# A change to a kernel

A Trainium2 kernel in Tile. Each change is traced through the code before it is run; then its result is given, and at the end why.

## The inputs

From the reference program:

~~~python
kernel_name = 'mk_adaln_d1_jaxref_r4_51b11c'
_drawn_inputs = setup_inputs
def setup_inputs(seed: int=0):
    np.random.seed(seed)
    _w = jnp.asarray
    def _L0_attn_setup():
        import jax, jax.numpy as jnp
        import numpy as np
        EMBED_DIM = 256
        NUM_HEADS = 16
        HEAD_DIM = EMBED_DIM // NUM_HEADS
        key = jax.random.key(seed)
        k1, k2, k3, k4 = jax.random.split(key, 4)
        B, S, D = (2, 512, EMBED_DIM)
        x = jax.random.normal(k1, (B, S, D), dtype=jnp.float32)
        xpos = jax.random.randint(k2, (B, S), 0, 512, dtype=jnp.int32)
        qkv_w = jax.random.normal(k3, (3 * D, D), dtype=jnp.float32) * D ** (-0.5)
        proj_w = jax.random.normal(k4, (D, D), dtype=jnp.float32) * D ** (-0.5)
        proj_b = jnp.zeros((D,), dtype=jnp.float32)
        return {'x': x, 'xpos': xpos, 'qkv_w': qkv_w, 'proj_w': proj_w, 'proj_b': proj_b}
    _L0_attn_in = _L0_attn_setup()
    def _L0_ffn_setup():
        import jax, jax.numpy as jnp
        import numpy as np
        B, T, D, H, R, N = (16, 256, 256, 64, 64, 8)
        key = jax.random.key(seed)
        ks = jax.random.split(key, 8)
        s = lambda k, shape, fan: jax.random.normal(k, shape, jnp.float32) / np.sqrt(fan)
        return {'x': jax.random.normal(ks[0], (B, T, D), jnp.float32), 'W_base': s(ks[1], (D, D), D), 'b_base': jnp.zeros((D,), jnp.float32), 'W_enc': s(ks[2], (N, D, H), D), 'b_enc': jnp.zeros((N, H), jnp.float32), 'W_dec': s(ks[3], (N, H, D), H), 'b_dec': jnp.zeros((N, D), jnp.float32), 'W_down': s(ks[4], (N, D, R), D), 'b_down': jnp.zeros((N, R), jnp.float32), 'W_up': s(ks[5], (N, R, D), R), 'b_up': jnp.zeros((N, D), jnp.float32), 'connected_idx': jnp.arange(N, dtype=jnp.int32)}
    _L0_ffn_in = _L0_ffn_setup()
    _L0_c = _w((lambda *s: np.random.randn(*s).astype(np.float32) * 0.05)(4, 256))
    _L0_wmod = _w((lambda *s: np.random.randn(*s).astype(np.float32) * 0.05)(256, 6 * 256) * 256 ** (-0.5))
    _d = {'L0_attn_x': _L0_attn_in['x'], 'L0_attn_xpos': _L0_attn_in['xpos'], 'L0_attn_qkv_w': _L0_attn_in['qkv_w'], 'L0_attn_proj_w': _L0_attn_in['proj_w'], 'L0_attn_proj_b': _L0_attn_in['proj_b'], 'L0_ffn_W_base': _L0_ffn_in['W_base'], 'L0_ffn_b_base': _L0_ffn_in['b_base'], 'L0_ffn_W_enc': _L0_ffn_in['W_enc'], 'L0_ffn_b_enc': _L0_ffn_in['b_enc'], 'L0_ffn_W_dec': _L0_ffn_in['W_dec'], 'L0_ffn_b_dec': _L0_ffn_in['b_dec'], 'L0_ffn_W_down': _L0_ffn_in['W_down'], 'L0_ffn_b_down': _L0_ffn_in['b_down'], 'L0_ffn_W_up': _L0_ffn_in['W_up'], 'L0_ffn_b_up': _L0_ffn_in['b_up'], 'L0_ffn_connected_idx': _L0_ffn_in['connected_idx'], 'L0_c': _L0_c, 'L0_wmod': _L0_wmod}
    _x0 = _d['L0_attn_x']
    _d['L0_attn_x'] = jax.random.normal(jax.random.fold_in(jax.random.key(seed), 1), (4, 1024, 256), dtype=_x0.dtype)
    del _x0
    return _d
def setup_inputs(seed=0):
    import zlib
    import numpy as np
    out = dict(_drawn_inputs(seed))
    spreads = {'L0_attn_proj_b': (0.0, 0.565),
     'L0_ffn_b_base': (0.0, 0.316),
     'L0_ffn_b_enc': (0.0, 0.1),
     'L0_ffn_b_dec': (0.0, 0.1),
     'L0_ffn_b_down': (0.0, 0.472),
     'L0_ffn_b_up': (0.0, 0.343)}
    factors = {'L0_attn_qkv_w': 2.818, 'L0_attn_proj_w': 2.766}
    for name, (base, spread) in spreads.items():
        noise = np.random.default_rng([zlib.crc32(name.encode()), seed]).standard_normal(out[name].shape)
        drawn = base * np.exp(spread * noise) if base else spread * noise
        out[name] = jnp.asarray(drawn.astype(out[name].dtype))
    for name, factor in factors.items():
        out[name] = (out[name] * factor).astype(out[name].dtype)
    return out
~~~

## The kernel

This version passes the check below. Parts that the changes do not touch are left out, as marked.

~~~python
from contextlib import ExitStack
import concourse.bass as bass
import concourse.tile as tile
from concourse import mybir
from concourse.masks import make_identity
from concourse._compat import with_exitstack
F32 = mybir.dt.float32
F32R = mybir.dt.float32r
I32 = mybir.dt.int32
U32 = mybir.dt.uint32
AF = mybir.ActivationFunctionType
ALU = mybir.AluOpType
AX = mybir.AxisListType
PSUM = bass.MemoryType.PSUM
P = 128
HD = 16
HG = 4
# ... lines 18 to 42 left out
):
    nc = tc.nc
    B, S, D = x.shape
    NE, _, FH = w_enc.shape
    R = w_down.shape[2]
    NT = S // P
    NC = D // P
    NG = D // (HG * HD)
    GC = P // (HG * HD)
    NPAIR = NE // 2
    SCALE = HD ** -0.5
    HALF = 512
    NH = S // HALF
    TH = HALF // P
    cst = ctx.enter_context(tc.tile_pool(name="cst", bufs=1))
    big = ctx.enter_context(tc.tile_pool(name="big", bufs=3, space=PSUM))
    accp = ctx.enter_context(tc.tile_pool(name="accp", bufs=1, space=PSUM))
    mscp = ctx.enter_context(tc.tile_pool(name="mscp", bufs=1, space=PSUM))
    def big_tile(shape, name):
        return big.tile(shape, F32, tag="big", name=name)
    def msc_tile(shape, name):
        return mscp.tile(shape, F32, tag="msc", name=name)
# ... lines 65 to 73 left out
    mean_w = cst.tile([P, P], F32, name="mean_w")
# ... lines 75 to 110 left out
    wdec = cst.tile([P, NPAIR, D], F32, name="wdec")
    fbias = cst.tile([P, NE * NC + NPAIR], F32, name="fbias")
    bdec_of = lambda e, c: fbias[:, e * NC + c : e * NC + c + 1]
    benc_of = lambda pr: fbias[:, NE * NC + pr : NE * NC + pr + 1]
# ... lines 115 to 124 left out
    with tc.tile_pool(name="stage", bufs=1) as stage:
# ... lines 126 to 159 left out
        for o in range(3 * NC):
            pt = big_tile([P, NC, P], f"pt_{o}")
# ... lines 162 to 178 left out
        for o in range(NC):
            pt = big_tile([P, NC, P], f"pp_{o}")
# ... lines 181 to 183 left out
        for b in range(B):
# ... lines 185 to 194 left out
            sg = stage.tile([P, 2, D], F32, tag="sg", name=f"sg_{b}", bufs=2)
            nc.vector.tensor_scalar(sg, pg, 0.0, 2.0, ALU.is_ge, ALU.mult)
            ab = stage.tile([P, 2, D], F32, tag="ab", name=f"ab_{b}", bufs=2)
            nc.vector.tensor_scalar_add(sg, sg, -1.0)
            nc.vector.tensor_tensor(ab, pg, sg, ALU.mult)
            nc.vector.scalar_tensor_tensor(ab, ab, 0.25, sg, ALU.max, ALU.mult)
            nc.sync.dma_start(gates[b].unsqueeze(0), ab[0:1])
        pf = big_tile([P, NE * NC + NPAIR], "pf")
        nc.tensor.transpose(pf, fb, ident[: NE * NC + NPAIR, : NE * NC + NPAIR])
        nc.vector.tensor_copy(fbias, pf)
        nc.vector.tensor_copy(connf, conn_i)
        neg = stage.tile([P, NE], F32, name="neg")
        nc.vector.tensor_scalar(neg, connf, 0.0, float(NE), ALU.is_lt, ALU.mult)
        nc.vector.tensor_tensor(connf, connf, neg, ALU.add)
        nc.vector.tensor_scalar(connf, connf, 0.0, float(NE - 1), ALU.max, ALU.min)
        upper = stage.tile([P, 1], F32, name="upper")
        nc.vector.tensor_scalar(upper, part_f, float(R), float(-R), ALU.is_ge, ALU.mult)
        part_r = cst.tile([P, 1], F32, name="part_r")
        nc.vector.tensor_tensor(part_r, part_f, upper, ALU.add)
    wp = ctx.enter_context(tc.tile_pool(name="wp", bufs=2))
    st = ctx.enter_context(tc.tile_pool(name="st", bufs=3))
    FULL = 0.86
    later = []
    def defer(steps, f):
        later.append([steps, f])
    def tick():
        for entry in list(later):
            entry[0] -= 1
            if entry[0] <= 0:
                later.remove(entry)
                entry[1]()
    spare = [0]
    def spare_tile(shape, name, two):
        spare[0] += 1
        if two and spare[0] % 2:
            return accp.tile(shape, F32, tag="acc", name=name)
        return msc_tile(shape, name)
    def norm_items(src_of, dst_of, shift, scale, b, half, name, last=False):
        s = {}
        def stats(t):
            if t == 0:
                s["mv"] = st.tile([P, TH, 2], F32, tag="mv", name=f"mv_{name}")
            bs = st.tile([P, 6], F32, tag="bs", name=f"bs_{name}_{t}")
            nc.vector.bn_stats(bs, src_of(t))
            nc.vector.bn_aggr(s["mv"][:, t, :], bs)
        def spread():
            ve = st.tile([P, TH], F32, tag="ve", name=f"ve_{name}")
            nc.vector.tensor_scalar_add(ve, s["mv"][:, :, 1], EPS)
            s["rstd"] = st.tile([P, TH], F32, tag="rstd", name=f"rstd_{name}")
            nc.gpsimd.tensor_tensor(s["rstd"], ve, neghalf, ALU.pow)
            s["xh"] = wp.tile([P, TH, D], F32, tag="half", name=f"xh_{name}", bufs=3)
        def centre(t):
            eng = nc.vector if last else nc.gpsimd
            eng.tensor_scalar(
                s["xh"][:, t, :],
                src_of(t),
                s["mv"][:, t, 0:1],
                s["rstd"][:, t : t + 1],
                ALU.subtract,
                ALU.mult,
            )
        def turn(c):
            pt = spare_tile([P, TH, P], f"ptn_{name}_{c}", last)
            for t in range(TH):
                nc.tensor.transpose(pt[:, t, :], s["xh"][:, t, c * P : (c + 1) * P], ident)
            nc.scalar.activation(
                dst_of()[:, c, half * HALF : (half + 1) * HALF],
                pt.rearrange("p t q -> p (t q)"),
                AF.Identity,
# ... lines 264 to 278 stand in the diff
                CA,
                b,
# ... lines 281 to 291 stand in the diff
        def part(n, which, h, c, s={}):
            hT = hT_of[b]
            key = (which, b, ch)
            hs = slice(h * HALF, (h + 1) * HALF)
            if c == 0:
                if h == 0:
                    full[key] = wp.tile(
                        [P, S], F32, tag=f"{which}full", name=f"{which}full_{b}_{ch}", bufs=1
                    )
                    split[key] = wp.tile(
                        [P, 2, S], F32R, tag=f"{which}hl", name=f"{which}hl_{b}_{ch}", bufs=1
                    )
                s[key, h] = msc_tile([P, HALF], f"p{which}_{b}_{ch}_{h}")
            pq = s[key, h]
            nc.tensor.matmul(
                pq,
                wqkv[:, c, n * D + ch * P : n * D + (ch + 1) * P],
                hT[:, c, hs],
                start=(c == 0),
                stop=(c == NC - 1),
            )
            if c == NC - 1:
                fu, hl = full[key], split[key]
                nc.scalar.copy(fu[:, hs], pq)
                nc.gpsimd.tensor_copy(hl[:, 0, hs], fu[:, hs])
                nc.gpsimd.tensor_tensor(
                    hl[:, 1, hs], fu[:, hs], hl[:, 0, hs].bitcast(F32), ALU.subtract
                )
        return [
            ("D", FULL, [lambda n=n, w=w, h=h, c=c: part(n, w, h, c) for c in range(NC)])
            for n, w in enumerate("qk")
            for h in range(NH)
        ]
    def v_all(b):
        def part(u, t, s={}):
            hT = hT_of[b]
            if t == 0:
                s[b, u] = msc_tile([P, 2, D], f"pvp_{b}_{u}")
            pv = s[b, u]
            t0 = (2 * u + t) * P
            for c in range(NC):
                nc.tensor.matmul(
                    pv[:, t, :],
                    hT[:, c, t0 : t0 + P],
                    wqkv[:, c, 2 * D : 3 * D],
                    start=(c == 0),
                    stop=(c == NC - 1),
                )
            if t == 1:
                for g in range(NG):
                    va = vaug[(b * NG + g) % NV]
                    nc.vector.tensor_copy(
                        va[:, 2 * u : 2 * u + 2, :, 0::2],
                        pv[:, :, g * HG * HD : (g + 1) * HG * HD].rearrange(
                            "p t (j e) -> p t j e", e=HD
                        ),
                    )
        return [("D", FULL, [lambda u=u, t=t: part(u, t) for t in range(2)]) for u in range(NT // 2)]
    duos = {}
    def expand(b, g, i):
        ch, r0 = g // GC, (g % GC) * HG * HD
        for which, order in (("q", (0, 0, 1, 1)), ("k", (0, 1, 0, 1))):
            hl = split[which, b, ch]
            t = wp.tile([P, S], F32R, tag=f"{which}64", name=f"{which}64_{b}_{g}_{i}", bufs=3)
            r = slice(r0 + 2 * i * HD, r0 + (2 * i + 2) * HD)
            for n, part in sorted(enumerate(order), key=lambda x: x[1]):
                nc.sync.dma_start(t[n::4, :].bitcast(F32), hl[r, part, :].bitcast(F32))
            duos[which, b, g, i] = t
    def strips(b, g):
        ch, r0 = g // GC, (g % GC) * HG * HD
        for which, tiles in (("k", ks), ("q", qs)):
            nc.sync.dma_start(
                tiles[(b * NG + g) % 2][0::2, :], full[which, b, ch][r0 : r0 + HG * HD, :]
            )
    aT_of = {}
    urgent = []
    def row_max(b, g):
        n = (b * NG + g) % 2
        mx = st.tile([P, NH, HG, NT], F32, tag="mx", name=f"mx_{b}_{g}", bufs=2)
        def to_row():
            pm = msc_tile([P, P], f"pmx_{b}_{g}")
            nc.tensor.transpose(pm, mpad[n], ident)
            mrow = st.tile([HG * NT, P], F32, tag="mrow", name=f"mrow_{b}_{g}", bufs=2)
            nc.vector.tensor_copy(mrow, pm[: HG * NT, :])
            nc.sync.dma_start(mdram[n].rearrange("j (t c) -> (j t) c", c=P), mrow)
            defer(1, lambda: nc.sync.dma_start(qs[n][1::STRIP, :], mdram[n]))
        for i in range(2):
            q, k = duos["q", b, g, i], duos["k", b, g, i]
            for qt in range(NT):
                for h in range(NH):
                    ps = big_tile([P, 2, HALF], f"ps_{b}_{g}_{qt}_{h}_{i}")
                    for a in range(2):
                        r = slice(a * DUO, (a + 1) * DUO)
                        nc.tensor.matmul(
                            ps[:, a, :],
                            q[r, qt * P : (qt + 1) * P],
                            k[r, h * HALF : (h + 1) * HALF],
# ... lines 389 to 391 left out
                    nc.vector.tensor_reduce(
                        mx[:, h, 2 * i : 2 * i + 2, qt], ps, AX.X, ALU.max, negate=True
                    )
                    if i == 1 and qt == NT - 1 and h == NH - 1:
                        nc.vector.tensor_tensor(
                            mpad[n][:, : HG * NT].rearrange("p (j t) -> p j t", t=NT),
                            mx[:, 0],
# ... lines 399 to 405 stand in the diff
        few = [GC * HG * HALF // P, P]
        rs = st.tile([P, few[0]], F32, tag="rs", name=f"rs_{b}_{ch}_{h}", bufs=2)
        nc.sync.dma_start(rs, sdram[n].rearrange("j (a c) -> (j a) c", c=few[0]))
        def flip():
            nc.vector.reciprocal(rs, rs)
            nc.sync.dma_start(rdram[n].rearrange("j (a c) -> (j a) c", c=few[0]), rs)
        def back():
            su = wp.tile([P, HALF], F32, tag="su", name=f"su_{b}_{ch}_{h}", bufs=1)
            nc.sync.dma_start(su, rdram[n].unsqueeze(1).to_broadcast([GC * HG, HD, HALF]))
            defer(1, lambda: scaled(b, ch, h, su))
        defer(1, flip)
        defer(2, back)
# ... lines 418 to 423 stand in the diff
        ch, r0 = g // GC, (g % GC) * HG * HD
        acc = {}
        def weigh(h, kt, es):
            if kt == 0:
                acc[h] = accp.tile([P, HALF], F32, tag="acc", name=f"pv_{b}_{g}_{h}")
            for j in range(HG):
                nc.tensor.matmul(
                    acc[h][j * STRIP : (j + 1) * STRIP, :],
                    va[:, kt, j, :],
                    es[j // 2][:, j % 2, :],
                    start=(kt == 0),
                    stop=(kt == NT - 1),
                )
            if kt == NT - 1:
                if b not in aT_of:
                    aT_of[b] = wp.tile([P, NC, S], F32, tag="aT", name=f"aT_{b}", bufs=2)
                ou = wp.tile([P, HALF], F32, tag="ou", name=f"ou_{b}_{g}_{h}", bufs=1)
# ... lines 441 to 450 stand in the diff
                r = slice(j * STRIP, (j + 1) * STRIP)
                nc.tensor.matmul(
                    pair[j // 2][:, j % 2, :],
                    k[r, kt * P : (kt + 1) * P],
                    q[r, h * HALF : (h + 1) * HALF],
                    start=True,
                    stop=True,
                )
            es = []
            for i in range(2):
                e = wp.tile([P, 2, HALF], F32, tag="es", name=f"es_{b}_{g}_{h}_{kt}_{i}", bufs=4)
                nc.scalar.activation(e, pair[i], AF.Exp, scale=SCALE)
                es.append(e)
            return lambda: weigh(h, kt, es)
# ... lines 465 to 470 stand in the diff
            for h in range(NH):
                nc.sync.dma_start(
                    s["x"][:, h * TH : (h + 1) * TH, :], src[:, h * TH : (h + 1) * TH, :]
                )
            s["gt"] = wp.tile([P, 2, D], F32, tag="gt", name=f"gt_{b}", bufs=1)
            nc.sync.dma_start(s["gt"], gates[b].partition_broadcast(P))
        def per_chunk(t):
            return t.unsqueeze(1).to_broadcast([P, NC, D])
        def gate_proj():
            ga = s["gt"][:, 0, :]
            s["wpg"] = wp.tile([P, NC, D], F32, tag="wg", name=f"wpg_{b}", bufs=1)
            nc.gpsimd.tensor_tensor(s["wpg"], wproj, per_chunk(ga), ALU.mult)
            s["gpb"] = wp.tile([P, D], F32, tag="gxb", name=f"gpb_{b}", bufs=1)
            nc.gpsimd.tensor_tensor(s["gpb"], ga, pb, ALU.mult)
        def biased(u, what):
            xs = s["x"][:, 2 * u : 2 * u + 2, :]
            nc.gpsimd.tensor_tensor(xs, xs, s[what].unsqueeze(1).to_broadcast([P, 2, D]), ALU.add)
        def project(u, t):
            if t == 0:
                s["po"] = spare_tile([P, 2, D], f"ppj_{b}_{u}", last)
            t0 = (2 * u + t) * P
            for c in range(NC):
                nc.tensor.matmul(
                    s["po"][:, t, :],
                    aT_of[b][:, c, t0 : t0 + P],
                    s["wpg"][:, c, :],
                    start=(c == 0),
                    stop=(c == NC - 1),
                )
            if t == 1:
                xs = s["x"][:, 2 * u : 2 * u + 2, :]
# ... lines 502 to 532 stand in the diff
                s["h2T"][:, c, hs],
                start=(c == 0),
# ... lines 535 to 553 stand in the diff
                two,
# ... lines 555 to 589 stand in the diff
            nc.vector.tensor_reduce(least, loss, AX.X, ALU.min)
            hit = small([P, NE], "hit")
            nc.vector.tensor_scalar(hit, loss, least, None, ALU.is_equal)
            cand = small([P, NE], "cand")
            nc.vector.scalar_tensor_tensor(cand, hit, -float(NE), iota_e, ALU.mult, ALU.add)
            first = small([P, 1], "first")
            nc.vector.tensor_reduce(first, cand, AX.X, ALU.min)
            one = small([P, NE], "one")
            nc.vector.scalar_tensor_tensor(one, cand, first, connf, ALU.is_equal, ALU.mult)
            adp = small([P, 1], "adp")
            nc.vector.tensor_reduce(adp, one, AX.X, ALU.add)
            def rows(what, mult, part, add=0.0):
                f = small([P, 1], f"{what}f")
                if part is not None:
                    nc.vector.tensor_scalar(f, adp, float(mult), part, ALU.mult, ALU.add)
                else:
                    nc.vector.tensor_scalar(f, adp, float(mult), None, ALU.mult)
                if add:
                    nc.vector.tensor_scalar_add(f, f, float(add))
# ... lines 609 to 611 left out
            def gather(dst, table, idx):
                n = table.shape[0]
# ... lines 614 to 620 left out
            s["wd"] = small([P, NC, R], "wd")
# ... lines 622 to 624 left out
            rr = rows("rr", R, part_r)
            s["bd"] = small([P, 1], "bd")
            gather(s["bd"], b_down.rearrange("n (r o) -> (n r) o", o=1), rr)
            s["wu"] = small([P, D], "wu")
# ... lines 629 to 638 stand in the diff
        def narrow(c):
            if c == 0:
                s["pmid"] = spare_tile([P, HALF], f"pmid_{b}", last)
            for h in range(NH):
                nc.tensor.matmul(
                    s["pmid"][h * R : (h + 1) * R, :],
                    s["wd"][:, c, :],
                    s["h2T"][:, c, h * HALF : (h + 1) * HALF],
                    start=(c == 0),
                    stop=(c == NC - 1),
                )
            if c == NC - 1:
                s["mid"] = wp.tile([P, HALF], F32, tag="mid", name=f"mid_{b}", bufs=1)
                nc.scalar.activation(s["mid"], s["pmid"], AF.Relu, bias=s["bd"])
        dst = out[b].rearrange("(t p) d -> p t d", p=P)
        def final(u, t):
            if t == 0:
                s["po"] = spare_tile([P, 2, D], f"pf_{b}_{u}", last)
            po = s["po"]
            t0 = (2 * u + t) * P
            r = slice(t0 // HALF * R, (t0 // HALF + 1) * R)
            for c in range(NC):
                nc.tensor.matmul(
                    po[:, t, :], s["h2T"][:, c, t0 : t0 + P], s["wbg"][:, c, :], start=(c == 0), stop=False
                )
            nc.tensor.matmul(
                po[:, t, :],
                s["mid"][r, t0 % HALF : t0 % HALF + P],
                s["wu"][r, :],
                start=False,
                stop=True,
            )
            if t == 1:
# ... lines 672 to 705 stand in the diff
                item = self.items[self.at]
                if item[0] == "at":
                    if step < item[1]:
                        return None
                elif item[0] == "wait":
                    self.until = step + item[1]
                elif item[0] == "need":
                    if item[1] not in done:
# ... lines 714 to 719 stand in the diff
            return None
    def all_of(*streams):
        while any(s.at < len(s.items) for s in streams):
# ... lines 723 to 728 stand in the diff
                        f()
                    break
    all_of(Stream(norm_first(0)))
    all_of(Stream(qk_chunk(0, 0)))
    for i in range(2):
        expand(0, 0, i)
    strips(0, 0)
    maxima = row_max(0, 0)
    ahead = Stream(v_all(0))
    for n in range(PAIRS):
        next(maxima)
        if n == PAIRS // 2:
            expand(0, 1, 0)
        if n % 8 == 7:
            item = ahead.head(0)
            ahead.at += 1
            for f in item[2]:
# ... lines 746 to 759 stand in the diff
    while later:
# ... lines 761 to 824 stand in the diff
                    credit -= cost
                    continue
# ... lines 827 to 852 stand in the diff
    "L0_attn_proj_w",
    "L0_attn_proj_b",
    "L0_ffn_W_base",
# ... lines 856 to 868 left out
def kernel(**inputs):
# ... lines 870 to 872 left out
    from concourse import mybir as _mybir
    from concourse.bass_utils import run_bass_kernel_spmd as _run
    nc = _bacc.Bacc("TRN2", target_bir_lowering=False, num_devices=1)
    arrays, args = {}, []
    for name in _INS:
        a = _np.ascontiguousarray(inputs[name])
        arrays[f"in_{name}_dram"] = a
        args.append(
            nc.dram_tensor(
                f"in_{name}_dram", a.shape, _mybir.dt.from_np(a.dtype), kind="ExternalInput"
            ).ap()
        )
    shape = tuple(inputs["L0_attn_x"].shape)
    args.append(nc.dram_tensor("out_0_dram", shape, F32, kind="ExternalOutput").ap())
# ... lines 887 to 890 left out
~~~

## The check

Each version is built for the chip and then run in the instruction-level simulator with its race detector on. The run must end, and the outputs must be finite and agree with the reference within bounds. A version can fail by a data race, a semaphore race, a deadlock, NaN or inf, wrong values, a read of memory that it has not written, or a refusal by the build. The simulator fills memory that was never written with NaN and refuses most reads of bytes that still belong to an earlier tile. Tile gives a tile its slot at its first write; tiles of one tag take their slots in the order in which the code first writes them, while other ready work may be reordered; a deadlock over slots is found when the kernel is built. The race detector takes semaphore waits and drains, with what follows from them, as order. Queue order serves between TensorE's matmuls and transposes, except in the row-tile case below; on another engine it does not order a compute instruction's write after an earlier compute instruction's read, whatever the distance. It also counts as data races, when nothing orders them, two engines on one PSUM bank and 32-partition quadrant, reads included; two matmuls from different row tiles of one tiling mode into one bank and quadrant; and two Pool instructions in which different Q7 cores both read or both write the same 16 partitions, the cores being counted from each operand's start partition. A wait on an engine's compute instruction covers its earlier compute instructions. Most reads of SBUF or PSUM bytes last written under another tensor's name are refused, padding included.

## Change 1, to the kernel above

~~~diff
--- before.py
+++ after.py
@@ -264,15 +264,17 @@
                 bias=modc[:, shift, c, b : b + 1],
                 scale=modc[:, scale, c, b : b + 1],
             )
-        first = [("X", lambda t=t: stats(t)) for t in range(TH)] + [("X", spread)]
-        first += [("X", lambda t=t: centre(t)) for t in range(TH)]
-        return first, [("D", 0.45, [lambda c=c: turn(c)]) for c in range(NC)]
+        items = [("X", lambda t=t: stats(t)) for t in range(TH)] + [("take", "half"), ("X", spread)]
+        items += [("X", lambda t=t: centre(t)) for t in range(TH)] + [("wait", 2)]
+        items += [("D", 0.45, [lambda c=c: turn(c)]) for c in range(NC)] + [("give", "half")]
+        return items
     hT_of = {}
     def norm_first(b):
         def alloc():
             hT_of[b] = wp.tile([P, NC, S], F32, tag="hT", name=f"hT_{b}", bufs=1)
-        n = [
-            norm_items(
+        items = [("X", alloc)]
+        for half in range(NH):
+            items += norm_items(
                 lambda t, half=half: x_in[b, (half * TH + t) // 2][:, t % 2, :],
                 lambda: hT_of[b],
                 SA,
@@ -281,11 +283,6 @@
                 half,
                 f"n1_{b}_{half}",
             )
-            for half in range(NH)
-        ]
-        items = [("X", alloc)]
-        for first, turns in n:
-            items += first + [("wait", 3)] + turns
         return items
     full, split = {}, {}
     def qk_chunk(b, ch):
@@ -399,7 +396,7 @@
                             mx[:, 1],
                             ALU.min,
                         )
-                        urgent.append(("D", 0.25, [to_row]))
+                        urgent.append(("D", 0.0, [to_row]))
                     yield
     def turned(b, ch, h):
         n = ch * NH + h
@@ -418,6 +415,13 @@
     def scaled(b, ch, h, su):
         part = aT_of[b][:, ch, h * HALF : (h + 1) * HALF]
         nc.gpsimd.tensor_tensor(part, part, su, ALU.mult)
+    last_su = []
+    def scaled_last():
+        for u in range(2):
+            cols = slice(u * HALF // 2, (u + 1) * HALF // 2)
+            nc.vector.reciprocal(last_su[0][:, cols], last_su[0][:, cols])
+            part = aT_of[B - 1][:, NC - 1, (NH - 1) * HALF :][:, cols]
+            nc.vector.tensor_tensor(part, part, last_su[0][:, cols], ALU.mult)
     def step_of(b, g):
         n = b * NG + g
         q, k, va = qs[n % 2], ks[n % 2], vaug[n % NV]
@@ -441,10 +445,16 @@
                 nc.scalar.copy(ou, acc[h])
                 to = slice(r0, r0 + HG * HD)
                 nc.sync.dma_start(aT_of[b][to, ch, h * HALF : (h + 1) * HALF], ou[0::2, :])
+                if (b, ch, h) == (B - 1, NC - 1, NH - 1):
+                    if not last_su:
+                        last_su.append(wp.tile([P, HALF], F32, tag="su", name="su_last", bufs=1))
+                    nc.sync.dma_start(last_su[0][to, :], ou[1::2, :])
+                    return
                 j0 = (g % GC) * HG
                 nc.sync.dma_start(sdram[ch * NH + h][j0 : j0 + HG, :], ou[1::STRIP, :])
                 if g % GC == GC - 1:
                     defer(1, lambda: turned(b, ch, h))
+                    defer(5, lambda: done.add((b, ch, h)))
         def begin(h, kt):
             pair = [big_tile([P, 2, HALF], f"pt_{b}_{g}_{h}_{kt}_{i}") for i in range(2)]
             for j in range(HG):
@@ -465,6 +475,7 @@
         return begin
     def post(b, last=False):
         s = {}
+        parts = NH if last else 1
         def load():
             s["x"] = wp.tile([P, NT, D], F32, tag="x", name=f"x_{b}", bufs=1)
             src = x[b].rearrange("(t p) d -> p t d", p=P)
@@ -502,31 +513,30 @@
                 nc.vector.tensor_tensor(xs, s["po"], xs, ALU.add)
         def alloc():
             s["h2T"] = wp.tile([P, NC, S], F32, tag="h2T", name=f"h2T_{b}", bufs=1)
-            s["acc"] = st.tile([P, NE, NC], F32, tag="acc", name=f"acc_{b}", bufs=2)
-        items = [("X", load), ("X", alloc), ("wait", 1), ("X", gate_proj)]
-        items += [("X", lambda u=u: biased(u, "gpb")) for u in range(NT // 2)]
-        norm = [
-            norm_items(
-                lambda t, half=half: s["x"][:, half * TH + t, :],
+            s["acc"] = st.tile([P, NE, NC, parts], F32, tag=f"acc{parts}", name=f"acc_{b}", bufs=1)
+        def normed(half):
+            return norm_items(
+                lambda t: s["x"][:, half * TH + t, :],
                 lambda: s["h2T"],
                 SB,
                 CB,
                 b,
                 half,
                 f"n2_{b}_{half}",
-                last,
-            )
-            for half in range(NH)
-        ]
-        proj = [
-            ("D", FULL, [lambda u=u, t=t: project(u, t) for t in range(2)]) for u in range(NT // 2)
-        ]
+                last and half == NH - 1,
+            )
+        def projected(u):
+            return ("D", FULL, [lambda t=t: project(u, t) for t in range(2)])
         def encode(pr, h, c):
             hs = slice(h * HALF, (h + 1) * HALF)
             if c == 0:
-                if h == 0:
-                    s["he", pr] = wp.tile([P, S], F32, tag="half", name=f"he_{b}_{pr}", bufs=3)
-                s["ph"] = spare_tile([P, HALF], f"ph_{b}_{pr}_{h}", last)
+                if last:
+                    s["he", pr, h] = wp.tile([P, HALF], F32, tag="half", name=f"he_{b}_{pr}_{h}", bufs=3)
+                elif h == 0:
+                    he = wp.tile([P, S], F32, tag="half", name=f"he_{b}_{pr}", bufs=3)
+                    for i in range(NH):
+                        s["he", pr, i] = he[:, i * HALF : (i + 1) * HALF]
+                s["ph"] = spare_tile([P, HALF], f"ph_{b}_{pr}_{h}", last and h == NH - 1)
             nc.tensor.matmul(
                 s["ph"],
                 wenc[:, c, 2 * pr : 2 * pr + 2, :].rearrange("p n h -> p (n h)"),
@@ -535,19 +545,19 @@
                 stop=(c == NC - 1),
             )
             if c == NC - 1:
-                nc.scalar.activation(s["he", pr][:, hs], s["ph"], AF.Relu, bias=benc_of(pr))
+                nc.scalar.activation(s["he", pr, h], s["ph"], AF.Relu, bias=benc_of(pr))
         def enc(pr, h):
             return ("D", FULL, [lambda c=c: encode(pr, h, c) for c in range(NC)])
         def decode(pr, c, h):
             hs = slice(h * HALF, (h + 1) * HALF)
-            if h == 0:
-                s["df"] = wp.tile([P, 2, S], F32, tag="df", name=f"df_{b}_{pr}_{c}", bufs=1)
-            df, he, h2T = s["df"], s["he", pr], s["h2T"]
+            if h == 0 or last:
+                s["df"] = wp.tile([P, 2, S], F32, tag="df", name=f"df_{b}_{pr}_{c}_{h}", bufs=1)
+            df, he, h2T = s["df"], s["he", pr, h], s["h2T"]
             two = big_tile([P, 2, HALF], f"pr_{b}_{pr}_{c}_{h}")
             for i in range(2):
                 r = slice(i * FH, (i + 1) * FH)
                 nc.tensor.matmul(
-                    two[:, i, :], wdec[r, pr, c * P : (c + 1) * P], he[r, hs], start=True, stop=True
+                    two[:, i, :], wdec[r, pr, c * P : (c + 1) * P], he[r, :], start=True, stop=True
                 )
             nc.vector.tensor_tensor(
                 df[:, :, hs],
@@ -555,35 +565,24 @@
                 h2T[:, c, hs].unsqueeze(1).to_broadcast([P, 2, HALF]),
                 ALU.subtract,
             )
-            if h == NH - 1:
+            if h == NH - 1 or last:
+                part = hs if last else slice(0, S)
                 for i in range(2):
                     e = 2 * pr + i
                     nc.scalar.activation(
-                        df[:, i, :],
-                        df[:, i, :],
+                        df[:, i, part],
+                        df[:, i, part],
                         AF.Square,
                         bias=bdec_of(e, c),
-                        accum_out=s["acc"][:, e, c : c + 1],
+                        accum_out=s["acc"][:, e, c, h if last else 0 : (h if last else 0) + 1],
                     )
-        items += proj[: NT // 4] + norm[0][0] + proj[NT // 4 :] + norm[0][1]
-        items += norm[1][0] + [enc(0, 0), ("wait", 2)] + norm[1][1] + [enc(0, 1), ("done", (b, 0))]
-        for pr in range(1, NPAIR):
-            if pr > 1:
-                items.append(("need", (b, "r", pr - 2)))
-            items += [enc(pr, 0), enc(pr, 1), ("done", (b, pr))]
-        items.append(("need", (b, "r", NPAIR - 1)))
-        again = []
-        for pr in range(NPAIR):
-            again.append(("need", (b, pr)))
-            again += [
-                ("R", lambda pr=pr, c=c, h=h: decode(pr, c, h)) for c in range(NC) for h in range(NH)
-            ]
-            again.append(("done", (b, "r", pr)))
         def small(shape, what, dt=F32):
             return st.tile(shape, dt, tag=what, name=f"{what}_{b}", bufs=1)
         def choose():
-            pl = spare_tile([P, NE, NC], f"pl_{b}", last)
-            nc.tensor.matmul(pl, mean_w, s["acc"], start=True, stop=True)
+            pl = spare_tile([P, NE, NC * parts], f"pl_{b}", last)
+            nc.tensor.matmul(
+                pl, mean_w, s["acc"].rearrange("p e c n -> p e (c n)"), start=True, stop=True
+            )
             loss = small([P, NE], "loss")
             nc.vector.tensor_reduce(loss, pl, AX.X, ALU.add)
             least = small([P, 1], "least")
@@ -629,10 +628,12 @@
             gather(s["wu"], w_up.rearrange("n r d -> (n r) d"), rr)
             s["gbb"] = wp.tile([P, D], F32, tag="gxb", name=f"gbb_{b}", bufs=1)
             gather(s["gbb"], b_up, rows("rb", 1, None))
-        def gate_out():
+        def gate_base():
             gb = s["gt"][:, 1, :]
             s["wbg"] = wp.tile([P, NC, D], F32, tag="wg", name=f"wbg_{b}", bufs=1)
             nc.gpsimd.tensor_tensor(s["wbg"], wbase, per_chunk(gb), ALU.mult)
+        def gate_out():
+            gb = s["gt"][:, 1, :]
             nc.gpsimd.tensor_tensor(s["wu"], s["wu"], gb, ALU.mult)
             nc.gpsimd.tensor_tensor(s["gbb"], s["gbb"], bbase, ALU.add)
             nc.gpsimd.tensor_tensor(s["gbb"], s["gbb"], gb, ALU.mult)
@@ -672,34 +673,67 @@
                 os_ = wp.tile([P, 2, D], F32, tag="os", name=f"os_{b}_{u}")
                 nc.vector.tensor_tensor(os_, po, s["x"][:, 2 * u : 2 * u + 2, :], ALU.add)
                 nc.sync.dma_start(dst[:, 2 * u : 2 * u + 2, :], os_)
-        items += [("D", 0.1, [choose]), ("X", gate_out)]
-        items += [("X", lambda u=u: biased(u, "gbb")) for u in range(NT // 2)]
-        items += [("wait", 1), ("D", FULL, [lambda c=c: narrow(c) for c in range(NC)]), ("wait", 1)]
-        items += [
+        def rec(pr, h):
+            return [("R", lambda c=c: decode(pr, c, h)) for c in range(NC)]
+        main = [("need", (b - 1, "end")), ("X", load), ("X", alloc), ("wait", 1), ("X", gate_proj)]
+        main += [("X", lambda u=u: biased(u, "gpb")) for u in range(NT // 2)]
+        for h in range(NH):
+            main += [("need", (b, ch, h)) for ch in range(NC)]
+            main += [projected(u) for u in range(h * NT // 4, (h + 1) * NT // 4)] + [("done", (b, "p", h))]
+        main.append(("X", gate_base))
+        norms = [[("need", (b, "p", h))] + normed(h) + [("done", (b, "n", h))] for h in range(NH)]
+        encs, recs = [], []
+        if last:
+            for h in range(NH):
+                encs.append(("need", (b, "n", h)))
+                for pr in range(NPAIR):
+                    encs += [("take", "half"), enc(pr, h), ("done", (b, pr, "e", h))]
+                    recs += [("need", (b, pr, "e", h))] + rec(pr, h) + [("give", "half")]
+        else:
+            encs += [("need", (b, "n", 0)), ("take", "half"), enc(0, 0), ("need", (b, "n", 1)), enc(0, 1)]
+            encs.append(("done", (b, 0, "e")))
+            for pr in range(1, NPAIR):
+                encs += [("take", "half"), enc(pr, 0), enc(pr, 1), ("done", (b, pr, "e"))]
+            for pr in range(NPAIR):
+                recs.append(("need", (b, pr, "e")))
+                recs += [("R", lambda pr=pr, c=c, h=h: decode(pr, c, h)) for c in range(NC) for h in range(NH)]
+                recs.append(("give", "half"))
+        recs.append(("done", (b, "r")))
+        tail = [("need", (b, "r")), ("D", 0.1, [choose]), ("X", gate_out)]
+        tail += [("X", lambda u=u: biased(u, "gbb")) for u in range(NT // 2)]
+        tail += [("wait", 1), ("D", FULL, [lambda c=c: narrow(c) for c in range(NC)]), ("wait", 1)]
+        tail += [
             ("D", 1.3, [lambda u=u, t=t: final(u, t) for t in range(2)]) for u in range(NT // 2)
         ]
-        return again, items
+        tail.append(("done", (b, "end")))
+        return [main] + norms + [encs, recs, tail]
     STEPS = NH * NT
-    LEAD = 3
+    BATCH = NG * STEPS
+    LEAD = 4
     PAIRS = 2 * NH * NT
     groups = [(b, g) for b in range(B) for g in range(NG)]
-    done = set()
+    parts = [(b, g, h) for b, g in groups for h in range(NH)]
+    parts[-3], parts[-2] = parts[-2], parts[-3]
+    first_step = {}
+    for n, (b, g, h) in enumerate(parts):
+        first_step.setdefault((b, g), n * NT)
+    done = {(-1, "end")}
+    held = {"half": 3}
     class Stream:
-        def __init__(self, items):
-            self.items, self.at, self.until = items, 0, 0
+        def __init__(self, items, by=0):
+            self.items, self.at, self.until, self.by = items, 0, 0, by
             self.parts = []
-        def begun(self):
-            return sum(cost for cost, _ in self.parts)
-        def cost(self):
-            rest = self.items[self.at :]
-            return self.begun() + sum(i[1] * len(i[2]) if i[0] == "D" else FULL * (i[0] == "R") for i in rest)
         def pace(self, step):
-            most, due = 0.0, self.begun()
+            most, due = 0.0, sum(cost for cost, _ in self.parts)
             for item in self.items[self.at :]:
                 if item[0] == "D":
                     due += item[1] * len(item[2])
+                elif item[0] == "R":
+                    due += FULL
                 elif item[0] == "by":
                     most = max(most, due / max(1, item[1] - step))
+            if self.by:
+                most = max(most, due / max(1, self.by - step))
             return most
         def head(self, step):
             while self.at < len(self.items) and step >= self.until:
@@ -714,6 +748,12 @@
                         return None
                 elif item[0] == "done":
                     done.add(item[1])
+                elif item[0] == "take":
+                    if not held[item[1]]:
+                        return None
+                    held[item[1]] -= 1
+                elif item[0] == "give":
+                    held[item[1]] += 1
                 elif item[0] != "by":
                     return item
                 self.at += 1
@@ -723,6 +763,7 @@
             for s in streams:
                 s.until = 0
                 item = s.head(10**9)
+                s.until = 0
                 if item is not None:
                     s.at += 1
                     for f in item[2] if item[0] == "D" else [item[1]]:
@@ -746,14 +787,18 @@
                 f()
     expand(0, 1, 1)
     def all_maxima():
-        for b, g in groups:
-            if (b, g) == (0, 0):
-                yield from maxima
-            else:
-                yield from row_max(b, g)
+        yield from maxima
+        for b, g in groups[1:]:
+            yield from row_max(b, g)
     def wanted(k):
-        n = min(2 * (k + 1) + 2 * LEAD, PAIRS * (k + 1) // (STEPS - LEAD))
-        return min(n, PAIRS * (len(groups) - 1))
+        ends = [(0, 0)] + [
+            (first_step[bg] - LEAD, PAIRS * (n + 1)) for n, bg in enumerate(groups[1:])
+        ]
+        del ends[-2]
+        for (k0, n0), (k1, n1) in zip(ends, ends[1:]):
+            if k < k1:
+                return n0 + (n1 - n0) * (k + 1 - k0) // (k1 - k0)
+        return ends[-1][1]
     scores = all_maxima()
     given = 0
     all_of(Stream(list(urgent)))
@@ -761,64 +806,71 @@
         tick()
     def fixed(b):
         moves, work = [], []
-        def after(g):
-            i = b * NG + g + 2
-            return groups[i] if i < len(groups) else None
+        k0 = b * BATCH
         def moved(g, i):
-            return ("X", lambda: expand(*after(g), i))
-        work += qk_chunk(b, 1) + [("by", 9), ("wait", 1), moved(0, 0), moved(0, 1)]
-        moves += [("at", STEPS), moved(1, 0), ("at", STEPS + 6), moved(1, 1)] if after(1) else []
+            return ("X", lambda: expand(*groups[b * NG + g + 2], i))
+        work += [("at", k0)] + qk_chunk(b, 1) + [("by", k0 + 8), ("wait", 1), moved(0, 0), moved(0, 1)]
+        moves += [("at", k0 + STEPS), moved(1, 0), ("at", k0 + STEPS + 6), moved(1, 1)]
         if b + 1 < B:
             def load():
                 for u in range(NT // 2):
                     x_in[b + 1, u] = load_two(b + 1, u)
-            work += [("at", STEPS - 4), ("X", load), ("at", STEPS)] + norm_first(b + 1)
-            work += [("by", 2 * STEPS), ("at", 2 * STEPS + 1)] + qk_chunk(b + 1, 0)
-            work += [("by", 2 * STEPS + 9), ("wait", 1), moved(2, 0), moved(2, 1)]
-            work += [("at", 3 * STEPS + 1)] + v_all(b + 1) + [("by", 4 * STEPS)]
-            moves += [("at", 3 * STEPS), moved(3, 0), ("at", 3 * STEPS + 6), moved(3, 1)]
-        return moves, work
-    RGAP = 2
-    weigh_last = None
-    for b in range(B):
-        lists = [[]] + list(fixed(b)) + (list(post(b - 1)) if b else [])
-        streams = [Stream(items) for items in lists]
-        streams[0].items = urgent
-        streams[0].at = len(urgent)
-        unit, credit, last_r = [], 0.0, -RGAP
-        for k in range(NG * STEPS):
-            g, n = divmod(k, STEPS)
-            if n == 0:
+            work += [("at", k0 + STEPS - 4), ("X", load), ("at", k0 + STEPS)] + norm_first(b + 1)
+            work += [("by", k0 + 2 * STEPS), ("at", k0 + 2 * STEPS + 1)] + qk_chunk(b + 1, 0)
+            work += [("by", k0 + 2 * STEPS + 8), ("wait", 1), moved(2, 0), moved(2, 1)]
+            work += [("at", k0 + 3 * STEPS + 1)] + v_all(b + 1) + [("by", k0 + 4 * STEPS - 2)]
+            moves += [("at", k0 + 3 * STEPS), moved(3, 0), ("at", k0 + 3 * STEPS + 6), moved(3, 1)]
+        return [moves, work]
+    with tc.manual_schedule(engines={mybir.EngineType.PE}):
+        weigh_last = None
+        now = Stream(urgent)
+        now.at = len(urgent)
+        streams = [now]
+        unit, credit, last_r = [], 0.0, 0
+        for k in range(len(parts) * NT):
+            b, g, h = parts[k // NT]
+            kt = k % NT
+            if k == first_step[b, g]:
+                n = b * NG + g
+                if n + 1 < len(groups):
+                    strips(*groups[n + 1])
+                if g == 0:
+                    streams += [Stream(items) for items in fixed(b)]
+                    if b:
+                        end = k + BATCH - (2 * STEPS + 4 if b == B - 1 else 0)
+                        streams += [Stream(items, end) for items in post(b - 1)]
+                if (b, g) == groups[-1]:
+                    ending = [Stream(items) for items in post(B - 1, last=True)]
+                    streams += ending
+            if kt == 0:
                 begin = step_of(b, g)
-                if b * NG + g + 1 < len(groups):
-                    strips(*groups[b * NG + g + 1])
-            rest = sum(s.cost() for s in streams)
-            pace = max([rest / (NG * STEPS - k)] + [s.pace(k) for s in streams])
-            credit = min(credit + pace, 2.0)
+            credit = min(credit + sum(s.pace(k) for s in streams), 2.0)
+            if k >= first_step[groups[-1]]:
+                credit = min(credit + 1.0, 2.0)
             tick()
-            weigh = begin(n // NT, n % NT)
+            weigh = begin(h, kt)
             for s in streams:
                 item = s.head(k)
-                if item is not None and item[0] == "R" and k - last_r >= RGAP:
+                if item is not None and item[0] == "R" and k - last_r >= (2 if b < B - 1 else 1):
                     s.at += 1
                     item[1]()
                     credit -= FULL
                     last_r = k
-            goal = wanted(b * NG * STEPS + k)
+            goal = wanted(k)
             half = given + (goal - given + 1) // 2
             while given < half:
-                next(scores, None)
+                next(scores)
                 given += 1
             if weigh_last is not None:
                 weigh_last()
             weigh_last = weigh
             while given < goal:
-                next(scores, None)
+                next(scores)
                 given += 1
-            free = 2
+            free = {}
             while True:
                 if unit:
-                    if credit < unit[0][0] / 2:
+                    if 0 < unit[0][0] and credit < unit[0][0] / 2 and now.at == len(urgent):
                         break
                     cost, f = unit.pop(0)
                     f()
@@ -827,26 +879,28 @@
                 took = False
                 for s in streams:
                     item = s.head(k)
-                    if item is None or item[0] == "R" or (item[0] == "X" and not free):
+                    if item is None or item[0] == "R":
                         continue
-                    s.at += 1
                     if item[0] == "X":
+                        if free.get(s, 2) == 0:
+                            continue
+                        free[s] = free.get(s, 2) - 1
                         item[1]()
-                        free -= 1
                     else:
                         unit = s.parts = [(item[1], f) for f in item[2]]
+                    s.at += 1
                     took = True
                     break
                 if not took:
                     break
         while unit:
             unit.pop(0)[1]()
+        weigh_last()
+        while later:
+            tick()
+        scaled_last()
+        done.update((B - 1, ch, h) for ch in range(NC) for h in range(NH))
         all_of(*streams)
-    weigh_last()
-    while later:
-        tick()
-    again, items = post(B - 1, last=True)
-    all_of(Stream(items), Stream(again))
 _INS = [
     "L0_attn_x",
     "L0_attn_qkv_w",
~~~

### Trace

1. The hunks, in order.
- `norm_items`, `norm_first`: one list with `take`/`give` of `"half"` around `xh` (tag `half`, bufs 3).
- `row_max`: `to_row` costs 0.0 (PSUM tag `msc`).
- `scaled_last`: new; reads `last_su[0]`, rewrites `aT` on VectorE.
- `weigh`: for (3,1,1) a DMA `ou[1::2]` into `su_last` (tag `su`, bufs 1); otherwise a deferred `done.add`.
- `post`: `acc` becomes `[P,NE,NC,parts]`, bufs 1; `he` and `df` per half when `last`; `choose` sums both parts; `gate_base` split off (tag `wg`); six streams.
- Scheduler: `parts[-3]`, `parts[-2]` swapped, `held`, new `pace` and `wanted`, one loop of steps under `tc.manual_schedule` for PE.

2. Numbers. B=4, NT=8, NC=2, NG=4, GC=2, NH=2, STEPS=16, BATCH=64, PAIRS=32, 32 parts, 256 steps. The last four parts become (3,2,0) at 224, (3,3,0) at 232, (3,2,1) at 240, (3,3,1) at 248. So `first_step[3,2]=224` and `first_step[3,3]=232`. Groups 14 and 15 use `qs[0]`, `qs[1]`, and `strips(3,3)` at 224 follows group 13's last `begin` at 223. `NV` is left out.

3. `wanted`. The ends are (0,0), (12,32), (28,64), …, (204,416), (220,448), (228,480), and `del ends[-2]` removes (220,448). From 204 to 228 the goal is 416+64(k−203)//24: 448 at k=215, 480 at k=227. The prologue draws 32 from `maxima`, so `yield from maxima` gives none. The 15 groups give 480 yields, and `next(scores)` is called 480 times, never past the end. Row maxima are ready by step 215 (needed at 224) and step 227 (needed at 232).

4. Is `expand` issued before its `row_max` looks up `duos`? Group (0,2) starts at k=12. `qk_chunk(0,1)` costs 8×0.86=6.88 by step 8: pace 0.86 per step, a part runs at credit ≥0.43, so the parts end near step 7 and both `moved(0,·)` near step 9. Group (0,3) starts at 28, with moves at 16 and 22. Group (1,0) starts at 44; `qk_chunk` runs at 33 to 40, moves near 41. In batch 3, group 15 starts at 216, with moves at 208 and 214. Tag `q64` bufs 3: the move at 208 takes the slot of (3,1,1), finished at 203. The move at 214 takes that of (3,2,0), whose reads (416 to 432) ended by 209.

5. `su_last` contents. The row sums came from `ou[1::STRIP]` and the values from `ou[0::2]`. V is copied to `va[..., 0::2]`. If every odd column of `vaug` holds ones, `ou[1::2]` gives row 2i+1 as the sum for row 2i's head, 16 rows per head. The fill of `vaug` is left out. Rows 0:64 are written in `weigh` at step 248 (g=2, `weigh_last` is one step late), and rows 64:128 by the final `weigh_last()` (g=3). `scaled_last` follows both, so all 128×512 elements are written before the reciprocal. Its operands are SBUF and start at partition 0.

6. Does `su_last` block the single `su` slot? (3,1,0) finishes in `weigh` at step 240, after that step's `tick()`. `turned` runs at 241, `flip` at 242, `back` at 243, `scaled` at 244, and `done.add` at 245. `su_3_1_0` is written at 243 and read at 244, before `su_last` is first written at 248. No later `su` tile exists. The `done` mark follows `scaled` by one step, so `projected` reads scaled `aT`.

7. Early start of `post(3, last=True)` at 232. `main` waits on (2,"end"), which covers tags `x`, `h2T`, `gt`, `wg`, `gxb`. Half 0 needs (3,0,0) and (3,1,0), available from 245. Half 1 needs (3,1,1), added only after `scaled_last()`. `gate_base` follows all four `projected` items in `main`, so `wpg` is read before `wbg` takes slot `wg`. `biased(·,"gbb")` rewrites `x` in `tail`, after (b,"r"), hence after both norms.

8. Can tag `acc` in `accp` (bufs 1) be asked for while `pv` is open? `spare_tile` uses it only when `two`. `project` passes `last`, not `last and h == NH-1`. So `projected(0)` and `projected(1)` of batch 3, with `last=True`, become eligible at step 245 inside the loop. The `ending` streams have `by=0` and no pace, but `credit + 1.0` applies from 232. Each item is 2×0.86, so both run between about 245 and 250, provided (2,"end") came: its deadline is 192+64−36=220.

9. `spare[0]` rises on every call, and an odd value with `two` yields `accp`. Two consecutive calls for u=0 and u=1 differ in parity unless an odd number of other calls falls between them. Streams of `post(2)` are finished by then. The norm and encode streams wait on (3,"p",0), set after u=1. `to_row` and `qk` use `msc_tile` directly. So exactly one of `ppj_3_0`, `ppj_3_1` has tag `acc`, whatever the starting parity.

10. State of `acc` then. `pv_3_2_1` is first written by `weigh(kt=0)` at step 241 and accumulates through `weigh(kt=7)` at step 248. In step 248 `weigh_last()` closes it with `nc.scalar.copy(ou, acc[h])` before the item loop. `pv_3_3_1` opens at 249. The slot is free in program order only during the item loop of step 248.

11. Timing. With idle streams, credit sits at the cap 2.0 at 245. `main.head` passes both needs. `projected(0)`: t=0 leaves 1.14, t=1 leaves 0.28. `projected(1)` is taken, 0.28<0.43 breaks. Step 246: credit 1.28, both parts run. Both tiles are first written at 245 and 246, while `pv_3_2_1` still awaits kt=5, 6, 7 (and kt=7 comes two steps later). `load` and `biased` are X items limited to 2 per step with one `wait`; they end a few steps after 232.

12. Consequence. The `acc` projection tile's first matmul needs the slot, released only after `pv_3_2_1`'s copy, which needs the `weigh` matmuls written later. If `manual_schedule` holds PE to program order, those matmuls stand behind the blocked one: a cycle found at build. The Trainium skill does not say what `manual_schedule` does. With reordering allowed, the remaining matmuls of `pv_3_2_1` could go first, then the projection, then `pv_3_3_1`. That path also needs `msc`, `big` and `es` tiles in tag order. The odd call at u=0 would stall `ppj` readers and then `pv_3_3_1`, but it could resolve. The call's name and PE argument point to fixed order.

13. Remaining places. `decode` with `last` writes `df[:,:,hs]` and squares the same `hs`. The four `acc[:,e,c,h]` entries per expert are all written before (b,"r"). `pl` is 8×4 fp32, inside one bank. `held` caps `half` tiles at three in flight. A non-last `he` held for pair 0 leaves slots for both `xh`, because later pairs come after (b,"n",1). In `all_of`, `po` under `project` and `ph` under `encode` run as whole D items.

14. Weighing. The strongest fault is step 12: a projection tile of tag `acc` written in the middle of an open `pv` accumulation, certain for either parity, under a fixed PE order. It is met at build, before any simulated fault. The unseen `vaug` fill ranks lower. The forecast is a slot deadlock, with a pass possible if PE work is still reordered around the wait.

Verdict before the run: it deadlocks (chance of passing: 22 in 100).

### Result

The version deadlocked.

~~~text
DeadlockException: Deadlock detected!
Tile wbg_3_8467 (needed by I-8468, InstTensorTensor from kernel.py::634) is waiting for a slot of tag 'wg' of pool 'wp' (bufs=1); all of that tag's slots are held by wpg_3_8039.
Tile ppj_3_0_8227 (needed by I-8228, InstMatmult from kernel.py::504) is waiting for a slot of tag 'acc' of pool 'accp' (bufs=1); all of that tag's slots are held by pv_3_2_1_8161.
If the tiles on a line above must be live at the same time, raise bufs= for their tag or give some of them another tag.
  line 941, in kernel: with _tile.TileContext(nc) as tc:
~~~

## Trying a fix

Steps 8 to 12 found it: `ppj_3_0` asks for the one `acc` slot held by the open `pv_3_2_1`; `wbg_3` waiting behind `wpg_3` follows from that. `project` must leave `accp` alone until the half that runs after the loop, as `encode` and `normed` already do.

~~~diff
--- before.py
+++ after.py
@@ -499,5 +499,5 @@
         def project(u, t):
             if t == 0:
-                s["po"] = spare_tile([P, 2, D], f"ppj_{b}_{u}", last)
+                s["po"] = spare_tile([P, 2, D], f"ppj_{b}_{u}", last and u >= NT // 4)
             t0 = (2 * u + t) * P
             for c in range(NC):
~~~

Projections 0 and 1 now take `msc`, where each item ends with its VectorE read before another item starts. Projections 2 and 3 need (3,1,1), marked done only after the final `weigh_last()`, so `acc` is closed by then. The other `two` users also wait for that half. `wpg_3` is then released. Remaining risk lies in what the deadlock hid, such as the left-out `vaug` fill read by `ou[1::2]`. A pass is likely. Chance of passing: 84 in 100.

The patched version read memory that it had not written, or went out of bounds.

~~~text
RuntimeError: Attempt to read data for sbuf tensor he_2_0_7181 (id: 873) accessed memory that's potentially conflicting with
  - he_1_3_5817 (line 536, id: 708)
~~~

### A second try, on top of the first

The first fault is gone: the build now ends, and a fault it hid shows. A read of `he_2_0` meets bytes still belonging to `he_1_3`, so part of `he_2_0` was unwritten. Taking `enc(0, 1)` advances `self.at` while its parts still wait in `unit`. The next step's R loop calls `head`, which passes `("done", (b, 0, "e"))`; `recs` comes later in `streams`, sees the mark and issues `decode`. In batch 3 the new gap of 1 likely lets the h=1 decode follow two steps after, each costing 0.86 credit, while `encode` at c=1, which writes that half, awaits 0.43. Program order then gives no dependency on the write. A mark must wait for its own stream's `parts`, which is the list `unit` empties; guarding `head` covers every pair, and `give` likewise.

~~~diff
--- before.py
+++ after.py
@@ -747,4 +747,6 @@
                     if item[1] not in done:
                         return None
+                elif item[0] in ("done", "give") and self.parts:
+                    return None
                 elif item[0] == "done":
                     done.add(item[1])
~~~

No decode can now be issued before the encode parts it reads, for either form of `he`. The item scan runs only with `unit` empty, so the guard cannot stall a stream there, and the final drain empties `parts` before `all_of`. Marks can come some steps later, which moves post work nearer its end but breaks no printed order. Left-out lines, such as the `vaug` fill, and faults later in the run are the remaining risk; a pass is more likely than not. Chance of passing: 80 in 100.

The patched version passed the check.

The pass confirms the guard: `decode` no longer reads `he` before `encode` has written it. Nothing ran on a chip. It cures the fault, at the price of marks that may come later. "A mark must wait" is too strong: holding R items back while `unit` is not empty would also serve. The gap of 1 as trigger and the guard on `give` were not tested alone. The first try looked for the remaining risk in left-out lines or SBUF space; the second fault stood in the printed `Stream` code.

## Why change 1 failed

The rule for the first fault comes from the message: with bufs=1, two tiles of one tag cannot be live together. Before the change `post(B - 1, last=True)` ran after the final `weigh_last()`, so no `pv` accumulation was open when `spare_tile` borrowed `acc`. That `tc.manual_schedule` holds PE to code order is likely, but the message does not print that edge.

The second fault has its own rule, from the check and the printed `Stream` code: Tile can order a read only after writes that the code issues before it, so a read that a mark in `done` lets through has to be issued after the instructions that the mark stands for; a mark set when an item is taken does not ensure that by itself. Before the change a decode needed a mark too, but `again` stood before `items` in `streams` and RGAP was 2. That left more steps for the pending part, a margin and not an order.

On a chip. The build stops while the instructions are being ordered, so no program exists and nothing reaches a chip.

The trace in hindsight. Steps 8, 10 and 12 decided the first fault. Step 11 is off in "Step 246: credit 1.28, both parts run": 1.28−0.86=0.42, below 0.43, so t=1 runs at 247. The first writes at 245 and 246 stand, but kt=5, 6, 7 are all outstanding only at 245, since `weigh_last()` writes kt=5 at 246 before the item loop. Step 9 is off in "set after u=1": `main.head` marks (3,"p",0) at step 246, once `projected(1)` has been taken and before its parts run. Its parity conclusion stands, because no other X or D item is taken while `unit` is not empty. The same early mark on an encode item is the second fault, since R items do not wait for `unit`; step 13 counted slots of `half` and did not follow that path. Step 12's hoped "could resolve" did not happen. Step 5 rested on the left-out `vaug` fill, and step 2 left the value of `NV` open; the patched version keeps `ou[1::2]` and `scaled_last()` and passed, so both held as far as the check tests them.

To carry over. When a tail phase is moved into the main loop, list every single-slot PSUM tag it borrows, and check at the step of each first write whether an accumulation on that tag is still open with matmuls written later. Check too that no read which a "done" mark lets through can be issued before the writes that the mark stands for, whether the mark waits for them or the reader does.
